# A change to a kernel

A Trainium2 kernel in raw Bass. Each change is traced through the code before it is run; then its result is given, and at the end why.

## The inputs

From the reference program:

~~~python
kernel_name = 'mk_flamingo_gated_d2_seqx_r8_06e8e5'
~~~

The reference program's inputs, by name, type and shape:

~~~text
x: float32 [32, 128, 128]
ctx_1024: float32 [32, 128, 128]
g_xattn: float32 [2]
g_ffn: float32 [2]
L0_xattn_Wq: float32 [128, 128]
L0_xattn_bq: float32 [128]
L0_xattn_Wk: float32 [128, 128]
L0_xattn_bk: float32 [128]
L0_xattn_Wv: float32 [128, 128]
L0_xattn_bv: float32 [128]
L0_xattn_Wo: float32 [128, 128]
L0_xattn_bo: float32 [128]
L0_ffn_Wg: float32 [128, 8]
L0_ffn_W1: float32 [8, 128, 256]
L0_ffn_W2: float32 [8, 256, 128]
L1_xattn_Wq: float32 [128, 128]
L1_xattn_Wkv: float32 [128, 256]
L1_ffn_gate_w: float32 [8, 128]
L1_ffn_w1: float32 [8, 128, 512]
L1_ffn_b1: float32 [8, 512]
L1_ffn_w2: float32 [8, 512, 128]
L1_ffn_b2: float32 [8, 128]
~~~

## The kernel

This version passes the check below. Parts that the changes do not touch are left out, as marked.

~~~python
from contextlib import ExitStack
import numpy as np
import concourse.bass as bass
from concourse import mybir
F32 = mybir.dt.float32
F16 = mybir.dt.float16
BF16 = mybir.dt.bfloat16
I32 = mybir.dt.int32
ALU = mybir.AluOpType
ACT = mybir.ActivationFunctionType
AX_X = mybir.AxisListType.X
P = 128
B = 32
D = 128
H = 16
HD = D // H
G = 4
J = 4
E = 8
T = B * P
PAIRS = B // 2
CAP = T // E
# ... lines 23 to 28 stand in the diff
LN_EPS = 1e-5
SHIFT = 16384.0
SCALE = (HD ** -0.5, D ** -0.5)
W1COLS = (HID[0], HID[1] + HID[1] // P)
WCOLS = (W1COLS[0] + HID[0], W1COLS[1] + HID[1] + D)
BITS = 2
CANDS = 2 ** BITS - 1
HIGH = 8
ROUNDS = 30 // BITS
# ... lines 38 to 44 left out
    first, delta = np.zeros((2, CANDS)), np.zeros((ROUNDS, CANDS))
    for phase, (t0, t1, unit) in enumerate(((0, HIGH, 2 ** LOW_BITS), (HIGH, ROUNDS, 1))):
# ... lines 47 to 49 left out
        first[phase] = sign * here[0]
# ... lines 51 to 56 left out
def constants():
    sign, limit, first, step, delta = search_tables()
    p = np.arange(P)[:, None]
    q = np.arange(P)[None, :]
    one = np.ones((P, 1))
    parts = [
# ... lines 63 to 70 left out
        ("segment8", one * (np.arange(E)[None, :] >= 0)),
        ("same_expert", p % E == q % E),
# ... lines 73 to 78 stand in the diff
        ("search_step", one * step.reshape(1, -1)),
        ("search_delta", one * delta.reshape(1, -1)),
# ... lines 81 to 89 left out
    rows = np.concatenate([tokens, tokens + T], axis=1).astype(np.int32)
    pads = np.zeros((2 * E * TILE, ROW), np.float32)
    pads[:, D] = PAD_ROW + np.arange(2 * E * TILE)
    pads[:, D + 3] = -1.0
    return at, np.concatenate(cols, axis=1), rows, pads
# ... lines 95 to 98 left out
        self.engine, self.sem, self.before, self.n = engine, sem, 0, 0
# ... lines 100 to 104 left out
    def link(self, instruction):
        instruction.then_inc(self.sem, 1)
        self.n += 1
        self.engine.wait_ge(self.sem, self.before + self.n)
class Pair:
    def __init__(self, layer, quarter, r):
        self.r, self.u = r, r % 2
        self.n = quarter + (PAIRS // 4) * layer
        self.p = quarter * 4 + r
        self.g = self.n * 4 + r
        self.h = self.n * 2 + r // 2
        self.b = self.p * 2
# ... lines 117 to 119 left out
        self.first, pairs = GROUPS[k]
        self.last = self.first + pairs - 1
        self.b, self.n = 2 * self.first, 2 * pairs
class Tile:
    def __init__(self, layer, i):
        self.i = i
        self.g = i + TILES[0] * layer
        self.u, self.t, self.f = self.g % 2, self.g % 3, self.g % 4
        self.banks = 1 + layer
# ... lines 129 to 136 stand in the diff
        def sb(name, shape, dt=F32):
            return ctx.enter_context(nc.sbuf_tensor(name, shape, dt))
        X = sb("X", [P, T])
        N = sb("N", [P, B, ROW])
        QS_N2 = sb("QS_N2", [P, 8 * H * P], F16)
        N2 = QS_N2[:, 0:2 * B * D].bitcast(F32).rearrange("p (b d) -> p b d", b=B)
        CONST = sb("CONST", [P, const_in.shape[1]])
        GATES = sb("GATES", [P, 4])
# ... lines 145 to 151 left out
        ROWS = sb("ROWS", [P, 2 * B], I32)
        WALL = sb("WALL", [P, E * max(WCOLS)])
# ... lines 154 to 163 left out
        RSTD_N = sb("RSTD_N", [P, 2, 2])
        OFFSET_N = sb("OFFSET_N", [P, 2, 2])
# ... lines 166 to 172 left out
        VA = sb("VA", [P, 4, 2, H, 32])
        MX = sb("MX", [P, 2, 32])
        MH = sb("MH", [32, 2, 2, P], F16)
        PT = sb("PT", [P, 2, H, P])
# ... lines 177 to 191 left out
        MASKG = sb("MASKG", [P, 2, 1 + NB, E], BF16)
        SHARE = sb("SHARE", [P, E], BF16)
        STARTF = sb("STARTF", [P, max(TILES)])
        PICK = sb("PICK", [P, 4, 2])
        PR = sb("PR", [P, B, E])
# ... lines 197 to 203 stand in the diff
        EX = sb("EX", [P, 8, E])
        PRT = PT[:, 0, 0:2, :].rearrange("p h q -> p (h q)")
# ... lines 206 to 215 left out
        THR = sb("THR", [P, E])
        SLOT = sb("SLOT", [P, 2, B], I32)
        NTM = max(TILES)
        TT = sb("TT", [P, 3, NTM, E])
        TV = sb("TV", [P, 4, NTM])
        TBL = sb("TBL", [P, 2, NTM], I32)
        CNTI = sb("CNTI", [P, E], I32)
        XG = PT[:, 0].rearrange("p h q -> p (h q)")[:, 0:6 * ROW].rearrange("p (u c w) -> p u c w", u=3, c=2)
        XGT = sb("XGT", [P, 2, TILE])
        META_ROW = sb("META_ROW", [P, 4, 2], I32)
# ... lines 226 to 232 stand in the diff
        (loaded, x_loaded, experts_loaded, cx0, cx1, x_stats, x_rstd, x_norm, front_t, front_kept, qk_done, hi_done, hl_done, v_done,
# ... lines 234 to 253 stand in the diff
            engine.sem_inc(settled, 1)
        def const(name):
            a, b = at[name]
            return CONST[:, a:b]
# ... lines 258 to 260 left out
        def pair_slots(layer, slot, entering=None):
            for p in range(-4, PAIRS + (3, 5)[layer]):
                if entering:
                    entering(p)
                slot(p, lambda d: Pair(layer, (p + d) // 4, (p + d) % 4) if 0 <= p + d < PAIRS else None)
# ... lines 266 to 268 left out
                    return Group(k)
        def tile_slots(layer, slot):
# ... lines 271 to 276 stand in the diff
            return X[:, pair.b * D:(pair.b + 2) * D].rearrange("p (c d) -> p c d", c=2)
        block = ctx.enter_context(nc.Block())
        @block.sync
        def _(sp):
            loads = [(CONST[:, :], const_in),
                     (X[:, 0:FIRST * D].rearrange("p (b d) -> p b d", b=FIRST), x_in[0:FIRST].rearrange("b p d -> p b d")),
                     (WSQ[:, :, :], wsq_in), (GATES[:, :], gates_in), (WG[:, :, :], wg_in), (VEC[:, :], vec_in)]
            assert len(loads) == LOADS
# ... lines 285 to 292 stand in the diff
                    sp.dma_start(WALL[:, cols], w1_in[:, cols]).then_inc(w_loaded, 16)
            AHEAD = (PAIRS, PAIRS + 1)
            def context(n):
                sp.wait_ge(qk_done, before(n.g - 1) if n.g not in AHEAD else PAIRS)
                sp.wait_ge(v_done, before(n.g - 3))
                sp.dma_start(CT[:, n.r, :], ctx_in[:, n.b * P:(n.b + 2) * P]).then_inc(CXS[n.u], 16)
            def attention_slot(p, pair):
                if a := pair(0):
                    sp.wait_ge(m_split, a.g + 1)
                    for part in range(2):
                        sp.dma_start(QS[96 + part:97 + part, a.r, :, :].rearrange("o h (c q) -> o (h c) q", c=2),
                                     MH[:, a.u, part, :]).then_inc(SHF[a.u], 16)
                if r := pair(2):
                    sp.wait_ge(WRITTEN[r.u], 48 * (r.h + 1))
                    sp.wait_ge(set_pool, 6)
                    sp.wait_ge(s_banks, before(8 * (r.g - 3)))
                    rows = spread[r.u, 0].rearrange("g j d s n -> j (d s) g n")
                    for j in range(J):
                        sp.dma_start(QS[24 * j:24 * j + 24, r.r, j:H:J, :], rows[j, :, :, :]).then_inc(SPREAD[r.u], 16)
                    sp.dma_start(KS[0:96, r.r, :, :], spread[r.u, 1].rearrange("g j d s n -> (j d s) g n")
                                 ).then_inc(SPREAD[r.u], 16)
                if (n := pair(4)) and n.g not in AHEAD:
                    context(n)
                if f := pair(3):
                    sp.wait_ge(SPREAD[f.u], 80 * f.h)
                    row = 3 * 2 * P
                    def write(part, queries, keys):
                        to = spread[f.u, 0, 0, 0, :, queries, :]
                        both = bass.AP(to.tensor, to.offset, [[row, P], [P * row + (keys - queries) * 2 * P, 2], [1, 2 * P]])
                        sp.dma_start(both, HL[:, f.u, part, :].rearrange("p (k n) -> p k n", k=2)).then_inc(WRITTEN[f.u], 16)
                    sp.wait_ge(hi_done, f.g + 1)
                    write(0, 1, 0)
# ... lines 325 to 365 stand in the diff
        @block.gpsimd
        def _(pool):
# ... lines 368 to 376 left out
            def attention_slot(layer):
# ... lines 378 to 386 stand in the diff
                        pool.wait_ge(x_norm, before(n.g - 1))
# ... lines 388 to 395 left out
                    if layer == 1 and a:
                        if d := group(1, p - 5):
# ... lines 398 to 407 stand in the diff
                        pool.wait_ge(n_copied, before(z.g - 1))
# ... lines 409 to 413 left out
                    if not a:
# ... lines 415 to 424 stand in the diff
                for k in range(len(GROUPS)):
                    d = Group(k)
                    turn = p - d.last - 5
                    if turn in (0, 1, 2):
                        count = 2 * d.n
# ... lines 430 to 449 stand in the diff
            act.wait_ge(loaded, 16 * LOADS)
# ... lines 451 to 522 left out
            def expert_layer(layer):
                if layer == 0:
                    act.wait_ge(shifted, 1)
                    nc.scalar.activation(PR[:, :, :], PR[:, :, :], ACT.Exp).then_inc(exp_e, 1)
                    for t in range(ROUNDS):
                        act.wait_ge(candidates, t + 2)
                        act.wait_ge(counted, t + 1)
                        nc.scalar.activation(HITS[:, CANDS - 1, :], PRT[:, :], ACT.Sign, bias=CAND[:, CANDS - 1:CANDS],
                                             accum_out=COUNT[:, CANDS - 1:CANDS]).then_inc(counted_act, 1)
# ... lines 532 to 537 stand in the diff
                        act.wait_ge(h_done, before(Tile(layer, a.i - 2).hb + a.banks) if a.i >= 2 else a.hb - a.i * a.banks)
                        nc.scalar.activation(XGT[:, a.u, :], bank[4 + a.u][:, 0:TILE], ACT.Copy).then_inc(xg_kept, 1)
# ... lines 540 to 557 left out
        def _(pe):
# ... lines 559 to 705 left out
            def expert_layer(layer):
                if layer == 0:
# ... lines 708 to 711 left out
                    for t in range(ROUNDS):
                        pe.wait_ge(mask_ready, t + 2)
                        pe.wait_ge(counted_act, t + 1)
# ... lines 715 to 725 stand in the diff
                hid = HID[layer]
# ... lines 727 to 733 stand in the diff
                        last.then_inc(xg_t, 1)
# ... lines 735 to 758 left out
        def _(dve):
# ... lines 760 to 767 left out
            V.tensor_copy(BEFORE[:, :], const("before")).then_inc(set_dve, 1)
            V.tensor_copy(ONES[:, :], const("ones")).then_inc(set_dve, 1)
            V.tensor_copy(SAME[:, :], const("same_expert")).then_inc(set_dve, 1)
# ... lines 771 to 777 stand in the diff
            V.tensor_scalar(out=BIAS[:, :], in0=VEC[:, 0:D], scalar1=GATES[:, 0:1], scalar2=None,
# ... lines 779 to 858 left out
            def attention_slot(layer):
                def slot(p, pair):
# ... lines 861 to 878 left out
                    if a:
# ... lines 880 to 882 left out
                        link(V.tensor_scalar(out=MH[:, a.u, 0, :], in0=top, scalar1=-1.0 / SHIFT, scalar2=None, op0=ALU.mult))
# ... lines 884 to 889 stand in the diff
                        dve.wait_ge(x_stats, n.g)
# ... lines 891 to 946 left out
            def over_b(x):
                return x.unsqueeze(2).broadcast_to([P, E, B])
            def over_e(x):
                return x.unsqueeze(1).broadcast_to([P, E, B])
            def by_row(x):
                return x.rearrange("p e b -> p b e")
            def tt(out, a, b, op):
                link(V.tensor_tensor(out=out, in0=a, in1=b, op=op))
            def ts(out, a, s1, op0, s2=None, op1=None):
                link(V.tensor_scalar(out=out, in0=a, scalar1=s1, scalar2=s2, op0=op0, **({"op1": op1} if op1 else {})))
# ... lines 957 to 986 stand in the diff
                reduce(ex[2], steps, ALU.add)
# ... lines 988 to 995 stand in the diff
                def over_i(x):
                    return x.unsqueeze(1).broadcast_to([P, n, E])
                tv = [TV[:, k, 0:n] for k in range(4)]
                tt(t0, idx, over_i(ex[4]), ALU.is_ge)
# ... lines 1000 to 1016 stand in the diff
                tt(tv[0], tv[0], tv[1], ALU.add)
                ts(tv[0], tv[0], float(WCOLS[layer]), ALU.mult)
                V.tensor_copy(TBL[:, 1, 0:n], tv[0]).then_inc(tables_ready, 1)
                dve.wait_ge(tables_ready, layer + 1)
            def probabilities(layer):
# ... lines 1022 to 1024 left out
                V.tensor_tensor(out=PR[:, :, :], in0=lg, in1=sm[0].unsqueeze(2).broadcast_to([P, B, E]),
                                op=ALU.subtract).then_inc(shifted, 1)
                dve.wait_ge(exp_e, layer + 1)
# ... lines 1028 to 1036 stand in the diff
                low_mask = (1 << LOW_BITS) - 1
                V.tensor_copy(NPASS[:, :], sm[1][:, 0:1]).then_inc(mask_ready, 1)
# ... lines 1039 to 1044 left out
                for t in range(ROUNDS):
# ... lines 1046 to 1068 left out
                    else:
                        link(found)
# ... lines 1071 to 1110 stand in the diff
                    dve.wait_ge(w_loaded, 16 * E)
                def slot(tile):
                    if a := tile(2):
                        if a.i >= 3:
                            dve.wait_ge(gelu_done, a.g - 2)
# ... lines 1116 to 1175 stand in the diff
    import concourse.bacc as bacc
    from concourse.bass_utils import run_bass_kernel_spmd
    f = lambda a: np.ascontiguousarray(a)
    over = lambda v: np.broadcast_to(np.asarray(v)[None, :], (P, v.shape[0]))
    at, const, rows, pads = constants()
# ... lines 1181 to 1209 left out
~~~

## The check

Each version is built for the chip and then run in the instruction-level simulator with its race detector on. The run must end, and the outputs must be finite and agree with the reference within bounds. A version can fail by a data race, a semaphore race, a deadlock, NaN or inf, wrong values, a read of memory that it has not written, or a refusal by the build. The simulator fills memory that was never written with NaN and refuses most reads of bytes that still belong to an earlier tile.

## Change 1, to the kernel above

~~~diff
--- before.py
+++ after.py
@@ -23,6 +23,7 @@
 HID = (256, 512)
 TILE = 256
 TILES = (T // TILE + E - 1, 2 * T // TILE + E - 1)
+BLOCKS = TILES[0] * (TILE // P)
 REG = T + TILE
 ROW = D + 4
 PAD_ROW = 2 * T
@@ -73,6 +74,10 @@
         ("segment_e", one * (np.arange(NB * E)[None, :] % E != 0)),
         ("region_share", one * (np.arange(E)[None, :] * (REG // P))),
         ("place", 2 * p + np.arange(2)[None, :]),
+        ("places", one * np.arange(P)[None, :]),
+        ("blocks", one * np.arange(BLOCKS)[None, :]),
+        ("batch", one * np.arange(B)[None, :]),
+        ("partition", one * p),
         ("search_sign", one * sign),
         ("search_limit", one * limit),
         ("search_first", one * first.reshape(1, -1)),
@@ -129,8 +134,10 @@
         self.hb = TILES[0] * layer + i * self.banks
 def program(nc, at, x_in, ctx_in, gates_in, wsq_in, wg_in, vec_in, w0_in, w1_in, const_in,
             rows_in, pads_in, out):
-    xs = [nc.dram_tensor(f"dispatched{k}", [E * REG + E * TILE, ROW], F32, kind="Internal").ap() for k in (0, 1)]
-    ys = [nc.dram_tensor(f"returned{k}", [PAD_ROW + T * k + 2 * E * TILE, D], F32, kind="Internal").ap() for k in (0, 1)]
+    normed = nc.dram_tensor("normed", [T, D], F32, kind="Internal").ap()
+    xs = nc.dram_tensor("dispatched", [E * REG + E * TILE, ROW], F32, kind="Internal").ap()
+    ys = [nc.dram_tensor(f"returned{k}", [rows, D], F32, kind="Internal").ap()
+          for k, rows in enumerate((TILES[0] * TILE, PAD_ROW + T + 2 * E * TILE))]
     spread = nc.dram_tensor("spread", [2, 2, G, J, HD, 3, 2 * P], F16, kind="Internal").ap()
     with ExitStack() as ctx:
         ctx.enter_context(nc.allow_low_precision(reason="counts up to 32 are exact in bfloat16"))
@@ -197,7 +204,11 @@
         RA = sb("RA", [P, E, B])
         RB = sb("RB", [P, E, B])
         RK = sb("RK", [P, E, B])
-        OH = sb("OH", [P, E, B])
+        RX = sb("RX", [P, 1 + E * B])
+        W0 = sb("W0", [P, B])
+        CUT = sb("CUT", [P, 2, B], I32)
+        LIST = sb("LIST", [P, BLOCKS], I32)
+        FIRST_IDS = sb("FIRST_IDS", [P, BLOCKS])
         MASK = sb("MASK", [P, E, B], BF16)
         SM = sb("SM", [P, 8, B])
         CN = sb("CN", [P, E], BF16)
@@ -226,7 +237,10 @@
         META_W = sb("META_W", [P, 4, 2])
         WR = XT_HL_WR[:, :].rearrange("p (u n) -> p u n", u=3)
         HT = sb("HT", [P, 2, HID[1] // P, TILE])
-        Y0 = PT[:, :, :, :].rearrange("p c h q -> p (c h q)").rearrange("p (b d) -> p b d", b=B)
+        YG = HT[:, :, :, :].rearrange("p u m n -> p (u m n)").rearrange("p (r c d) -> p r c d", r=8, c=2)
+        POS = HT[:, :, :, :].rearrange("p u m n -> p (u m n)").bitcast(BF16).rearrange("p (b n) -> p b n", b=B)
+        OWN = PT[:, 0, 8:16, :].rearrange("p h q -> p (h q)").bitcast(BF16)[:, 0:B * BLOCKS].rearrange("p (b n) -> p b n", b=B)
+        IDS = PT[:, 1].rearrange("p h q -> p (h q)").bitcast(BF16)[:, 0:2 * B * BLOCKS].rearrange("p (b k n) -> p b k n", b=B, k=2)
         YS = PT[:, 1].rearrange("p h q -> p (h q)")[:, 0:8 * D].rearrange("p (u c d) -> p u c d", u=4, c=2)
         bank = [ctx.enter_context(nc.psum_tensor(f"bank{k}", [P, 512], F32)) for k in range(8)]
         ST, MB, PF, PG, PA, PO = bank[0:2], bank[2:4], bank[4], bank[5], bank[6], bank[7]
@@ -234,20 +248,21 @@
          v_kept, written0, written1, spread0, spread1, m_banks, m_read, m_t, m_split, shift0, shift1, s_banks, exp_done,
          av_done, av_kept, o_t, o_kept, ok_t, ok_kept, wo_done, x_new, x_bias, bias_done, n_stats, n_rstd, n_copied, n_t,
          n_kept, lg_done, lg_kept, dve_own, pool_own, act_own, set_dve, set_pool, shifted, exp_e, lows_cut, lows_ready, candidates, counted_act,
-         mask_ready, counted, ranked, tables_ready, copied, scattered, pads, xg0, xg1, xg2, w_loaded, w_kept, meta,
-         xg_t, xg_kept, h_done, gelu_done, y_done, y_kept, sc0, sc1, sc2, sc3, yl0, yl1, yl2, yl3, combined, stored,
+         mask_ready, own, ids_p, ids_b, positions, listed, list_ready, normed_kept, counted, ranked, tables_ready, scattered, pads, xg0, xg1, xg2, w_loaded, w_kept, meta,
+         xg_t, xg_kept, h_done, gelu_done, y_done, y_kept, sc0, sc1, sc2, sc3, yl0, yl1, yl2, yl3, xa0, xa1, xa2, so0, so1, so2, so3, yg0, yg1, yg2, yg3, combined, stored,
          settled, g_shift, g_exp, g_mask, g_rank, g_read, g_sum, g_slot, g_weight) = (
             ctx.enter_context(nc.semaphore(n)) for n in """loaded x_loaded experts_loaded cx0 cx1 x_stats x_rstd x_norm front_t
             front_kept qk_done hi_done hl_done v_done v_kept written0 written1 spread0 spread1 m_banks m_read m_t m_split
             shift0 shift1 s_banks exp_done av_done av_kept o_t o_kept ok_t ok_kept wo_done x_new x_bias bias_done
             n_stats n_rstd n_copied n_t n_kept lg_done lg_kept dve_own pool_own act_own set_dve set_pool
-            shifted exp_e lows_cut lows_ready candidates counted_act mask_ready counted ranked tables_ready copied scattered pads xg0 xg1 xg2 w_loaded w_kept
-            meta xg_t xg_kept h_done gelu_done y_done y_kept sc0 sc1 sc2 sc3 yl0 yl1 yl2 yl3 combined stored settled
+            shifted exp_e lows_cut lows_ready candidates counted_act mask_ready own ids_p ids_b positions listed list_ready normed_kept counted ranked tables_ready scattered pads xg0 xg1 xg2 w_loaded w_kept
+            meta xg_t xg_kept h_done gelu_done y_done y_kept sc0 sc1 sc2 sc3 yl0 yl1 yl2 yl3 xa0 xa1 xa2 so0 so1 so2 so3 yg0 yg1 yg2 yg3 combined stored settled
             g_shift g_exp g_mask g_rank g_read g_sum g_slot g_weight""".split())
         WRITTEN, SPREAD = (written0, written1), (spread0, spread1)
         SHF, CXS, XGS = (shift0, shift1), (cx0, cx1), (xg0, xg1, xg2)
         SC = (sc0, sc1, sc2, sc3)
         YL = (yl0, yl1, yl2, yl3)
+        XA, SO, YGS = (xa0, xa1, xa2), (so0, so1, so2, so3), (yg0, yg1, yg2, yg3)
         def before(count):
             return max(count, 0) if isinstance(count, int) else count
         def settle(engine):
@@ -271,6 +286,17 @@
             n = TILES[layer]
             for i in range(-2, n + 1):
                 slot(lambda d: Tile(layer, i + d) if 0 <= i + d < n else None)
+        def await_rows(engine, a):
+            if a.g < TILES[0]:
+                engine.wait_ge(XA[a.t], 32 * (a.g // 3 + 1))
+            else:
+                engine.wait_ge(XGS[a.t], 16 * (a.g // 3 + 1 - len(range(a.t, TILES[0], 3))))
+        def await_results(engine, a):
+            turns, first = a.g // 4, len(range(a.f, TILES[0], 4))
+            if turns > first:
+                engine.wait_ge(SC[a.f], 32 * (turns - first))
+            elif turns:
+                engine.wait_ge(SO[a.f], 16 * turns)
         def batch(pair, c):
             return X[:, (pair.b + c) * D:(pair.b + c + 1) * D]
         def two(pair):
@@ -285,8 +311,8 @@
             for to, of in loads:
                 sp.dma_start(to, of).then_inc(loaded, 16)
             def padding(p):
-                if p in (0, 1):
-                    sp.dma_start(xs[p][E * REG:, :], pads_in[E * TILE:, :]).then_inc(pads, 16)
+                if p == 0:
+                    sp.dma_start(xs[E * REG:, :], pads_in[E * TILE:, :]).then_inc(pads, 16)
             def matrices(p):
                 if 2 <= p < 2 + E:
                     cols = slice((p - 2) * WCOLS[1], (p - 1) * WCOLS[1])
@@ -325,41 +351,45 @@
                     write(0, 2, 1)
                     sp.wait_ge(hl_done, f.g + 1)
                     write(1, 0, 2)
-            def expert_layer(layer):
-                sp.wait_ge(tables_ready, layer + 1)
+                if (y := pair(-3)) and y.g < PAIRS:
+                    sp.wait_ge(n_copied, y.g + 1)
+                    sp.dma_start(normed[y.b * P:(y.b + 2) * P, :].rearrange("(c p) d -> p c d", p=P),
+                                 N[:, y.b:y.b + 2, 0:D]).then_inc(normed_kept, 16)
+            def first_experts():
+                for i in range(TILES[0]):
+                    a = Tile(0, i)
+                    sp.wait_ge(y_kept, a.g + 1)
+                    sp.dma_start(ys[0][i * TILE:(i + 1) * TILE, :].rearrange("(c p) d -> p c d", p=P), YS[:, a.f, :, :]).then_inc(SO[a.f], 16)
+                for k in range(2):
+                    context(Pair(1, 0, k))
+            def second_experts():
+                sp.wait_ge(tables_ready, 2)
                 for e in range(E):
                     r = sp.value_load(CNTI[0:1, e:e + 1], min_val=0, max_val=T)
-                    sp.dma_start(xs[layer][bass.ds(r + e * REG, TILE), :],
+                    sp.dma_start(xs[bass.ds(r + e * REG, TILE), :],
                                  pads_in[e * TILE:(e + 1) * TILE, :]).then_inc(pads, 16)
-                sp.wait_ge(pads, 16 * (2 + E * (layer + 1)))
-                sp.wait_ge(scattered, 16 * B * (1, 3)[layer])
-                for i in range(TILES[layer]):
-                    a = Tile(layer, i)
-                    if a.g >= 3:
-                        sp.wait_ge(xg_t, a.g - 2)
-                        sp.wait_ge(meta, a.g - 2)
+                sp.wait_ge(pads, 16 * (1 + E))
+                sp.wait_ge(scattered, 16 * B * 2)
+                for i in range(TILES[1]):
+                    a = Tile(1, i)
+                    sp.wait_ge(xg_t, a.g - 2)
+                    sp.wait_ge(meta, before(i - 2))
                     r = sp.value_load(TBL[0:1, 0, i:i + 1], min_val=0, max_val=E * REG + (E - 1) * TILE)
                     sp.dma_start(XG[:, a.t, :, :],
-                                 xs[layer][bass.ds(r, TILE), :].rearrange("(p c) w -> p c w", c=2)).then_inc(XGS[a.t], 16)
-                if layer == 0:
-                    for k in range(2):
-                        context(Pair(1, 0, k))
+                                 xs[bass.ds(r, TILE), :].rearrange("(p c) w -> p c w", c=2)).then_inc(XGS[a.t], 16)
                 for r in range(4):
-                    sp.wait_ge(SC[r], 32 * len(range(r, TILES[0] + TILES[1] * layer, 4)))
+                    sp.wait_ge(SC[r], 32 * len([g for g in range(TILES[0], TILES[0] + TILES[1]) if g % 4 == r]))
                 for k in range(4):
                     b = slice(8 * k, 8 * k + 8)
-                    y = ys[layer].rearrange("(b p) d -> p b d", p=P)
-                    if layer == 0:
-                        sp.dma_start(Y0[:, b, :], y[:, b, :]).then_inc(YL[k], 16)
-                    else:
-                        sp.dma_start(N[:, b, 0:D], y[:, B + 8 * k:B + 8 * k + 8, :]).then_inc(YL[k], 16)
-                        sp.dma_start(N2[:, b, 0:D], y[:, b, :]).then_inc(YL[k], 16)
+                    y = ys[1].rearrange("(b p) d -> p b d", p=P)
+                    sp.dma_start(N[:, b, 0:D], y[:, B + 8 * k:B + 8 * k + 8, :]).then_inc(YL[k], 16)
+                    sp.dma_start(N2[:, b, 0:D], y[:, b, :]).then_inc(YL[k], 16)
             pair_slots(0, attention_slot, padding)
-            expert_layer(0)
+            first_experts()
             pair_slots(1, attention_slot, matrices)
-            expert_layer(1)
+            second_experts()
             for k in range(4):
-                sp.wait_ge(combined, 4 + k + 1)
+                sp.wait_ge(combined, PAIRS + k + 1)
                 sp.dma_start(out[8 * k:8 * k + 8].rearrange("b p d -> p b d"),
                              X[:, 8 * k * D:(8 * k + 8) * D].rearrange("p (b d) -> p b d", b=8)).then_inc(stored, 16)
             sp.wait_ge(stored, 64)
@@ -378,9 +408,13 @@
                 def slot(p, pair):
                     n, a, z = pair(4), pair(0), pair(-2)
                     todo = stores(p) if layer == 1 else []
+                    if layer == 1:
+                        for ahead in (4, 5) if p == -4 else (5,):
+                            if g := pair(ahead):
+                                gather_results(g)
                     if layer == 1 and a and not group(1, p - 5):
                         for k, b in todo[0:1]:
-                            dispatch(1, k, b)
+                            dispatch(k, b)
                         todo = todo[1:]
                     if n:
                         pool.wait_ge(x_stats, n.g + 1)
@@ -398,10 +432,10 @@
                             pool.wait_ge(g_weight, d.k + 1)
                         for unit, (k, b) in zip((3, 4, 5, 6), todo):
                             pool.wait_ge(s_banks, 8 * a.g - 4 + unit + 1)
-                            dispatch(1, k, b)
+                            dispatch(k, b)
                     if layer == 1 and p == PAIRS + 1:
                         for k, b in todo[0:4]:
-                            dispatch(1, k, b)
+                            dispatch(k, b)
                         todo = todo[4:]
                     if z:
                         pool.wait_ge(n_stats, z.g + 1)
@@ -415,10 +449,16 @@
                         if d := group(layer, p - 5):
                             pool.wait_ge(g_weight, d.k + 1)
                         for k, b in todo:
-                            dispatch(1, k, b)
+                            dispatch(k, b)
                 return slot
-            def dispatch(layer, k, b):
-                pool.indirect_dma_start(xs[layer][:, :], bass.IndirectOffsetOnAxis(ap=SLOT[:, k, b:b + 1], axis=0),
+            def gather_results(g):
+                if g.p >= 8:
+                    pool.wait_ge(combined, g.p - 7)
+                for c in range(2):
+                    pool.indirect_dma_start(YG[:, g.p % 8, c, :], None, ys[0][:, :],
+                                            bass.IndirectOffsetOnAxis(ap=SLOT[:, 0, g.b + c:g.b + c + 1], axis=0)).then_inc(YGS[g.r], 16)
+            def dispatch(k, b):
+                pool.indirect_dma_start(xs[:, :], bass.IndirectOffsetOnAxis(ap=SLOT[:, k, b:b + 1], axis=0),
                                         N[:, b, :], None).then_inc(scattered, 16)
             def stores(p):
                 todo = []
@@ -430,20 +470,32 @@
                         ends = (0, 2, 7, 12) if d.n == 6 else (0, count, count, count)
                         todo += [(i % 2, d.b + i // 2) for i in range(ends[turn], ends[turn + 1])]
                 return todo
-            def expert_layer(layer):
-                if layer == 0:
-                    pool.wait_ge(copied, 1)
-                    for b in range(B):
-                        dispatch(0, 0, b)
-                for i in range(TILES[layer]):
-                    a = Tile(layer, i)
+            def first_experts():
+                pool.wait_ge(own, 1)
+                nc.gpsimd.tensor_tensor(out=IDS[:, :, 1, :], in0=OWN[:, :, :], in1=const("batch").unsqueeze(2).broadcast_to([P, B, BLOCKS]),
+                                        op=ALU.mult).then_inc(ids_b, 1)
+                pool.wait_ge(normed_kept, 16 * PAIRS)
+                pool.wait_ge(list_ready, 1)
+                for i in range(TILES[0]):
+                    a = Tile(0, i)
+                    if a.g >= 3:
+                        pool.wait_ge(xg_t, a.g - 2)
+                    for c in range(2):
+                        pool.indirect_dma_start(XG[:, a.t, c, 0:D], None, normed[:, :],
+                                                bass.IndirectOffsetOnAxis(ap=LIST[:, 2 * i + c:2 * i + c + 1], axis=0)).then_inc(XA[a.t], 16)
+                for r in range(4):
+                    pool.wait_ge(SO[r], 16 * len(range(r, TILES[0], 4)))
+            def second_experts():
+                for i in range(TILES[1]):
+                    a = Tile(1, i)
                     pool.wait_ge(y_kept, a.g + 1)
                     for c in range(2):
-                        pool.indirect_dma_start(ys[layer][:, :], bass.IndirectOffsetOnAxis(ap=META_ROW[:, a.f, c:c + 1], axis=0),
+                        pool.indirect_dma_start(ys[1][:, :], bass.IndirectOffsetOnAxis(ap=META_ROW[:, a.f, c:c + 1], axis=0),
                                                 YS[:, a.f, c, :], None).then_inc(SC[a.f], 16)
-            for layer in range(2):
-                pair_slots(layer, attention_slot(layer))
-                expert_layer(layer)
+            pair_slots(0, attention_slot(0))
+            first_experts()
+            pair_slots(1, attention_slot(1))
+            second_experts()
         @block.scalar
         def _(act):
             chain = Chain(act, act_own)
@@ -532,6 +584,8 @@
                         if t == 0:
                             act.wait_ge(lows_cut, 1)
                             nc.scalar.activation(LOWS[:, :], LOW_I[:, :], ACT.Copy).then_inc(lows_ready, 1)
+                    act.wait_ge(own, 1)
+                    nc.scalar.activation(IDS[:, :, 0, :], OWN[:, :, :], ACT.Copy, scale=const("partition")).then_inc(ids_p, 1)
                 def slot(tile):
                     if a := tile(1):
                         act.wait_ge(xg_t, a.g + 1)
@@ -715,11 +769,19 @@
                         nc.tensor.matmul(PO[:, 0:CANDS], SAME[:, :], COUNT[:, :], start=True, stop=True).then_inc(counted, 1)
                     pe.wait_ge(mask_ready, ROUNDS + 2)
                     transpose(PF[:, 0:E], FOUND[0:E, 2:3].bitcast(F32).broadcast_to([E, P]), E).then_inc(counted, 1)
-                    pe.wait_ge(mask_ready, ROUNDS + 3)
+                    pe.wait_ge(mask_ready, ROUNDS + 4)
                     nc.tensor.matmul(PO[:, 0:E], ONES[:, :], CN[:, :], start=True, stop=True)
                     rank()
-                    pe.wait_ge(mask_ready, ROUNDS + 4)
+                    pe.wait_ge(mask_ready, ROUNDS + 5)
                     rank()
+                    pe.wait_ge(ids_p, 1)
+                    pe.wait_ge(ids_b, 1)
+                    for b in range(B):
+                        if b % (B // 4) == 0:
+                            pe.wait_ge(positions, 4 * b // B + 1)
+                        last = nc.tensor.matmul(PA[:, 0:2 * BLOCKS], POS[:, b, :], IDS[:, b, :, :].rearrange("p k n -> p (k n)"),
+                                                start=(b == 0), stop=(b == B - 1))
+                    last.then_inc(listed, 1)
                 else:
                     pe.wait_ge(g_mask, len(GROUPS) + 1)
                     nc.tensor.matmul(PG[:, 0:E], ONES[:, :], MASKG[:, len(GROUPS) % 2, 0, :], start=True, stop=True).then_inc(ranked, 1)
@@ -727,7 +789,7 @@
                 M = hid // P
                 def slot(tile):
                     if a := tile(1):
-                        pe.wait_ge(XGS[a.t], 16 * (a.g // 3 + 1))
+                        await_rows(pe, a)
                         pe.wait_ge(xg_kept, before(a.g - 1))
                         for c in range(2):
                             last = transpose(bank[4 + a.u][:, c * P:(c + 1) * P], XG[:, a.t, c, 0:D])
@@ -771,7 +833,8 @@
             V.tensor_copy(SHARE[:, :], const("region_share")).then_inc(set_dve, 1)
             V.memset(MASKG[:, 0, 0, :], 0.0).then_inc(set_dve, 1)
             V.memset(N[:, :, D:ROW], 0.0).then_inc(set_dve, 1)
-            dve.wait_ge(set_dve, 8)
+            V.memset(RX[:, 0:1], 0.0).then_inc(set_dve, 1)
+            dve.wait_ge(set_dve, 9)
             dve.wait_ge(act_own, 1)
             dve.wait_ge(bias_done, 1)
             link(V.tensor_tensor(out=VEC[:, 0:D], in0=PO[:, 0:D], in1=VEC[:, 0:D], op=ALU.add))
@@ -884,6 +947,13 @@
                         V.scalar_tensor_tensor(out=MH[:, a.u, 1, :], in0=top, scalar=-1.0 / SHIFT,
                                                in1=MH[:, a.u, 0, :], op0=ALU.mult, op1=ALU.subtract).then_inc(m_split, 1)
                     routing(0)
+                    if n and layer == 1:
+                        dve.wait_ge(YGS[n.r], 32 * (n.p // 4 + 1))
+                        for c in range(2):
+                            last = V.scalar_tensor_tensor(out=batch(n, c), in0=YG[:, n.p % 8, c, :], scalar=W0[:, n.b + c:n.b + c + 1],
+                                                          in1=batch(n, c), op0=ALU.mult, op1=ALU.add)
+                        last.then_inc(combined, 1)
+                        dve.wait_ge(combined, n.p + 1)
                     maxima(1)
                     if n:
                         dve.wait_ge(x_norm, before(n.g - 1))
@@ -957,30 +1027,22 @@
             def reduce(out, a, op):
                 link(V.tensor_reduce(out=out, in_=a, op=op, axis=AX_X))
             pr = PR[:, :, :].rearrange("p b e -> p e b")
-            ra, rb, rk, oh = RA[:, :, :], RB[:, :, :], RK[:, :, :], OH[:, :, :]
+            ra, rb, rk, mask = RA[:, :, :], RB[:, :, :], RK[:, :, :], MASK[:, :, :]
             sm = [SM[:, k, :] for k in range(8)]
             ex = [EX[:, k, :] for k in range(8)]
             less = over_b(const("expert_less_e"))
-            def first_best(values, best, to):
+            def first_best(values, best):
                 reduce(best, by_row(values), ALU.max)
                 tt(rb, values, over_e(best), ALU.is_ge)
                 tt(rb, rb, less, ALU.mult)
                 reduce(sm[7], by_row(rb), ALU.min)
-                tt(to, less, over_e(sm[7]), ALU.is_equal)
+                V.tensor_tensor(out=mask, in0=less, in1=over_e(sm[7]), op=ALU.is_equal).then_inc(mask_ready, 1)
             def ranks(n):
                 dve.wait_ge(ranked, n)
-                link(V.tensor_tensor_scan(out=rk.rearrange("p e b -> p (e b)"), data0=const("segment"), data1=PG[:, 0:E * B],
-                                          initial=0.0, op0=ALU.mult, op1=ALU.add))
-                link(V.tensor_copy(ex[1], RK[:, :, B - 1]))
-                tt(rk.rearrange("p e b -> p (e b)"), rk.rearrange("p e b -> p (e b)"), PG[:, 0:E * B], ALU.subtract)
-                tt(rk.rearrange("p e b -> p (e b)"), rk.rearrange("p e b -> p (e b)"), PF[:, 0:E * B], ALU.add)
-            def slot_of(choice, k):
-                tt(rb, choice, rk, ALU.mult)
-                reduce(sm[6], by_row(rb), ALU.add)
-                link(V.tensor_copy(SLOT[:, k, :], sm[6]))
-            def tables(layer):
-                n = TILES[layer]
-                link(V.tensor_copy(CNTI[:, :], ex[1]))
+                link(V.tensor_tensor_scan(out=RX[:, 1:E * B], data0=PG[:, 0:E * B - 1], data1=const("segment")[:, 1:E * B],
+                                          initial=0.0, op0=ALU.add, op1=ALU.mult))
+                tt(rk.rearrange("p e b -> p (e b)"), RX[:, 0:E * B], PF[:, 0:E * B], ALU.add)
+            def starts():
                 steps = TT[:, 0, :, :].rearrange("p i e -> p (i e)")[:, 0:2 * E * E].rearrange("p (e k) -> p e k", e=E)
                 tt(steps, ex[1].unsqueeze(2).broadcast_to([P, E, 2 * E]),
                    const("tile_steps").unsqueeze(1).broadcast_to([P, E, 2 * E]), ALU.is_gt)
@@ -988,8 +1050,8 @@
                 link(V.tensor_tensor_scan(out=ex[3], data0=const("segment8"), data1=ex[2], initial=0.0,
                                           op0=ALU.mult, op1=ALU.add))
                 tt(ex[4], ex[3], ex[2], ALU.subtract)
-                ts(ex[5], ex[4], -float(TILE), ALU.mult)
-                tt(ex[5], ex[5], const("expert_region"), ALU.add)
+            def tables(layer):
+                n = TILES[layer]
                 index = const("tile_index")[:, 0:n]
                 t0, t1 = TT[:, 0, 0:n, :], TT[:, 1, 0:n, :]
                 idx = index.unsqueeze(2).broadcast_to([P, n, E])
@@ -1000,17 +1062,21 @@
                 tt(t1, over_i(ex[3]), idx, ALU.is_gt)
                 tt(t0, t0, t1, ALU.mult)
                 reduce(tv[1], t0, ALU.add)
-                tt(t1, t0, over_i(ex[5]), ALU.mult)
-                reduce(tv[0], t1, ALU.add)
-                spare = ex[3][:, E - 1:E]
-                ts(spare, spare, -float(TILE), ALU.mult, float(E * REG), ALU.add)
-                ts(tv[2], tv[1], -1.0, ALU.mult, 1.0, ALU.add)
-                ts(tv[2], tv[2], spare, ALU.mult)
-                tt(tv[0], tv[0], tv[2], ALU.add)
-                ts(tv[2], index, float(TILE), ALU.mult)
-                tt(tv[0], tv[0], tv[2], ALU.add)
-                link(V.tensor_copy(TBL[:, 0, 0:n], tv[0]))
-                link(V.tensor_copy(STARTF[:, 0:n], tv[0]))
+                if layer == 1:
+                    link(V.tensor_copy(CNTI[:, :], ex[1]))
+                    ts(ex[5], ex[4], -float(TILE), ALU.mult)
+                    tt(ex[5], ex[5], const("expert_region"), ALU.add)
+                    tt(t1, t0, over_i(ex[5]), ALU.mult)
+                    reduce(tv[0], t1, ALU.add)
+                    spare = ex[3][:, E - 1:E]
+                    ts(spare, spare, -float(TILE), ALU.mult, float(E * REG), ALU.add)
+                    ts(tv[2], tv[1], -1.0, ALU.mult, 1.0, ALU.add)
+                    ts(tv[2], tv[2], spare, ALU.mult)
+                    tt(tv[0], tv[0], tv[2], ALU.add)
+                    ts(tv[2], index, float(TILE), ALU.mult)
+                    tt(tv[0], tv[0], tv[2], ALU.add)
+                    link(V.tensor_copy(TBL[:, 0, 0:n], tv[0]))
+                    link(V.tensor_copy(STARTF[:, 0:n], tv[0]))
                 tt(t1, t0, over_i(const("expert_less_e")), ALU.mult)
                 reduce(tv[0], t1, ALU.add)
                 ts(tv[1], tv[1], float(E), ALU.mult)
@@ -1028,9 +1094,6 @@
                 reduce(sm[0], PR[:, :, :], ALU.add)
                 link(V.reciprocal(sm[1], sm[0]))
                 tt(PR[:, :, :], PR[:, :, :], sm[1].unsqueeze(2).broadcast_to([P, B, E]), ALU.mult)
-            def fill(buffer, k, weight):
-                link(V.tensor_copy(buffer[:, :, D], ROWS[:, k * B:(k + 1) * B]))
-                link(V.tensor_copy(buffer[:, :, D + 1], weight))
             def route_by_experts():
                 sign, limit = const("search_sign"), const("search_limit")
                 first, step, delta = (const("search_" + n).rearrange("p (t m) -> p t m", m=CANDS) for n in ("first", "step", "delta"))
@@ -1071,40 +1134,56 @@
                         link(V.tensor_copy(FOUND[:, 1:2], CAND[:, 0:1]))
                         V.tensor_tensor(out=FOUND[:, 2:3], in0=FOUND[:, 0:1], in1=FOUND[:, 1:2], op=ALU.bitwise_or).then_inc(mask_ready, 1)
                 dve.wait_ge(counted, ROUNDS + 2)
-                thr = THR[:, :]
-                link(V.tensor_copy(thr, PF[:, 0:E]))
-                tt(ra, pr, over_b(thr), ALU.is_gt)
-                tt(oh, pr, over_b(thr), ALU.is_equal)
-                link(V.tensor_copy(MASK[:, :, :], oh))
+                thr = over_b(PF[:, 0:E])
+                V.tensor_tensor(out=mask, in0=pr, in1=thr, op=ALU.is_equal).then_inc(mask_ready, 1)
+                tt(ra, pr, thr, ALU.is_gt)
                 V.tensor_reduce(out=CN[:, :], in_=ra, op=ALU.add, axis=AX_X).then_inc(mask_ready, 1)
                 ranks(1)
                 ts(ex[0], PO[:, 0:E], -1.0, ALU.mult, float(CAP), ALU.add)
                 tt(rk, rk, over_b(ex[0]), ALU.is_lt)
-                tt(oh, oh, rk, ALU.mult)
-                tt(ra, ra, oh, ALU.add)
+                tt(rk, mask, rk, ALU.mult)
+                tt(ra, ra, rk, ALU.add)
                 reduce(sm[2], by_row(ra), ALU.max)
-                ts(sm[2], sm[2], -1.0, ALU.mult, 1.0, ALU.add)
-                tt(rb, ra, over_e(sm[2]), ALU.max)
-                tt(rk, pr, rb, ALU.mult)
-                ts(rb, rb, -1.0, ALU.add)
-                tt(rk, rk, rb, ALU.add)
-                first_best(rk, sm[3], oh)
-                V.tensor_copy(MASK[:, :, :], oh).then_inc(mask_ready, 1)
+                tt(rb, ra, over_e(sm[2]), ALU.subtract)
+                link(V.scalar_tensor_tensor(out=rk, in0=rb, scalar=2.0, in1=pr, op0=ALU.mult, op1=ALU.add))
+                first_best(rk, sm[3])
                 ranks(2)
-                tt(rk, rk, over_b(const("expert_region")), ALU.add)
-                slot_of(oh, 0)
-                fill(N, 0, sm[3])
+                tt(ex[1], RX[:, 0:E * B].rearrange("p (e b) -> p e b", e=E)[:, :, B - 1], PG[:, B - 1:E * B:B], ALU.add)
+                starts()
+                ts(ex[5], ex[4], float(TILE), ALU.mult)
+                tt(rk, rk, over_b(ex[5]), ALU.add)
+                tt(rb, mask, rk, ALU.mult)
+                reduce(sm[6], by_row(rb), ALU.add)
+                link(V.tensor_copy(SLOT[:, 0, :], sm[6]))
+            def list_tokens():
+                block, place = CUT[:, 0, :], CUT[:, 1, :]
+                link(V.tensor_scalar(out=block, in0=SLOT[:, 0, :], scalar1=7, scalar2=None, op0=ALU.arith_shift_right))
+                link(V.tensor_scalar(out=place, in0=SLOT[:, 0, :], scalar1=P - 1, scalar2=None, op0=ALU.bitwise_and))
+                link(V.tensor_copy(SM[:, 4:6, :], CUT[:, :, :]))
+                V.tensor_tensor(out=OWN[:, :, :], in0=const("blocks").unsqueeze(1).broadcast_to([P, B, BLOCKS]),
+                                in1=sm[4].unsqueeze(2).broadcast_to([P, B, BLOCKS]), op=ALU.is_equal).then_inc(own, 1)
+                part = B // 4
+                for k in range(4):
+                    V.tensor_tensor(out=POS[:, part * k:part * (k + 1), :], in0=const("places").unsqueeze(1).broadcast_to([P, part, P]),
+                                    in1=sm[5][:, part * k:part * (k + 1)].unsqueeze(2).broadcast_to([P, part, P]),
+                                    op=ALU.is_equal).then_inc(positions, 1)
+                link(V.tensor_scalar(out=W0[:, :], in0=sm[3], scalar1=GATES[:, 2:3], scalar2=None, op0=ALU.mult))
+                dve.wait_ge(listed, 1)
+                link(V.tensor_copy(FIRST_IDS[:, :], PA[:, 0:BLOCKS]))
+                V.scalar_tensor_tensor(out=LIST[:, :], in0=PA[:, BLOCKS:2 * BLOCKS], scalar=float(P), in1=FIRST_IDS[:, :],
+                                       op0=ALU.mult, op1=ALU.add).then_inc(list_ready, 1)
+                link(V.tensor_copy(N[:, :, D], ROWS[:, 0:B]))
             def expert_layer(layer):
                 if layer == 0:
                     probabilities(layer)
                     dve.wait_ge(experts_loaded, 32)
                     dve.wait_ge(n_copied, PAIRS)
                     route_by_experts()
-                    link(V.tensor_copy(ex[6], ex[1]))
-                    V.tensor_copy(ex[7], ex[6]).then_inc(copied, 1)
+                    list_tokens()
                 else:
                     dve.wait_ge(ranked, 3)
                     link(V.tensor_copy(ex[1], PG[:, 0:E]))
+                    starts()
                 tables(layer)
                 W, hid = WCOLS[layer], HID[layer]
                 if layer == 1:
@@ -1116,60 +1195,51 @@
                             dve.wait_ge(h_done, Tile(layer, a.i - 3).hb + a.banks)
                         r = dve.value_load(TBL[0:1, 1, a.i:a.i + 1], min_val=0, max_val=(E - 1) * W)
                         V.tensor_copy(WR[:, a.t, 0:W1COLS[layer]], WALL[:, bass.ds(r, W1COLS[layer])]).then_inc(w_kept, 1)
-                    if a := tile(1):
-                        dve.wait_ge(XGS[a.t], 16 * (a.g // 3 + 1))
-                        if a.g >= 4:
-                            dve.wait_ge(SC[a.f], 32 * (a.g // 4))
+                    if (a := tile(1)) and layer == 1:
+                        await_rows(dve, a)
+                        await_results(dve, a)
+                        dve.wait_ge(meta, a.i)
                         row = XG[:, a.t, :, :]
-                        if layer == 0:
-                            V.tensor_copy(META_ROW[:, a.f, :], row[:, :, D])
-                            V.tensor_copy(META_W[:, a.f, :], row[:, :, D + 1]).then_inc(meta, 1)
-                        else:
-                            dve.wait_ge(meta, a.g)
-                            is_first, is_second, w1, w2 = (PICK[:, k, :] for k in range(4))
-                            link(V.scalar_tensor_tensor(out=is_first, in0=row[:, :, D + 3], scalar=STARTF[:, a.i:a.i + 1],
-                                                        in1=const("place"), op0=ALU.subtract, op1=ALU.is_equal))
-                            V.tensor_tensor(out=w1, in0=is_first, in1=row[:, :, D + 1], op=ALU.mult)
-                            link(V.tensor_scalar(out=is_second, in0=is_first, scalar1=-1.0, scalar2=1.0, op0=ALU.mult, op1=ALU.add))
-                            V.scalar_tensor_tensor(out=META_ROW[:, a.f, :], in0=is_second, scalar=float(T), in1=row[:, :, D],
-                                                   op0=ALU.mult, op1=ALU.add)
-                            link(V.tensor_tensor(out=w2, in0=is_second, in1=row[:, :, D + 2], op=ALU.mult))
-                            V.tensor_tensor(out=META_W[:, a.f, :], in0=w1, in1=w2, op=ALU.add).then_inc(meta, 1)
-                    if a := tile(-1):
+                        is_first, is_second, w1, w2 = (PICK[:, k, :] for k in range(4))
+                        link(V.scalar_tensor_tensor(out=is_first, in0=row[:, :, D + 3], scalar=STARTF[:, a.i:a.i + 1],
+                                                    in1=const("place"), op0=ALU.subtract, op1=ALU.is_equal))
+                        V.tensor_tensor(out=w1, in0=is_first, in1=row[:, :, D + 1], op=ALU.mult)
+                        link(V.tensor_scalar(out=is_second, in0=is_first, scalar1=-1.0, scalar2=1.0, op0=ALU.mult, op1=ALU.add))
+                        V.scalar_tensor_tensor(out=META_ROW[:, a.f, :], in0=is_second, scalar=float(T), in1=row[:, :, D],
+                                               op0=ALU.mult, op1=ALU.add)
+                        link(V.tensor_tensor(out=w2, in0=is_second, in1=row[:, :, D + 2], op=ALU.mult))
+                        V.tensor_tensor(out=META_W[:, a.f, :], in0=w1, in1=w2, op=ALU.add).then_inc(meta, 1)
+                    if (a := tile(-1)) and layer == 0:
                         dve.wait_ge(y_done, a.g + 1)
-                        dve.wait_ge(meta, a.g + 1)
+                        await_results(dve, a)
+                        V.tensor_copy(YS[:, a.f, :, :].rearrange("p c d -> p (c d)"), bank[6 + a.u][:, 0:2 * D]).then_inc(y_kept, 1)
+                    if (a := tile(-1)) and layer == 1:
+                        dve.wait_ge(y_done, a.g + 1)
+                        dve.wait_ge(meta, a.i + 1)
                         y = bank[6 + a.u][:, 0:2 * D].rearrange("p (c d) -> p c d", c=2)
-                        if layer == 1:
-                            r = dve.value_load(TBL[0:1, 1, a.i:a.i + 1], min_val=0, max_val=(E - 1) * W)
-                            link(V.tensor_tensor(out=YS[:, a.f, :, :], in0=y,
-                                                 in1=WALL[:, bass.ds(r + (W - D), D)].unsqueeze(1).broadcast_to([P, 2, D]), op=ALU.add))
-                            y = YS[:, a.f, :, :]
+                        r = dve.value_load(TBL[0:1, 1, a.i:a.i + 1], min_val=0, max_val=(E - 1) * W)
+                        link(V.tensor_tensor(out=YS[:, a.f, :, :], in0=y,
+                                             in1=WALL[:, bass.ds(r + (W - D), D)].unsqueeze(1).broadcast_to([P, 2, D]), op=ALU.add))
                         for c in range(2):
-                            last = V.tensor_scalar(out=YS[:, a.f, c, :], in0=y[:, c], scalar1=META_W[:, a.f, c:c + 1],
+                            last = V.tensor_scalar(out=YS[:, a.f, c, :], in0=YS[:, a.f, c, :], scalar1=META_W[:, a.f, c:c + 1],
                                                    scalar2=None, op0=ALU.mult)
                         last.then_inc(y_kept, 1)
                 tile_slots(layer, slot)
-            def combine(layer, k):
+            def combine(k):
                 rows = slice(8 * k, 8 * k + 8)
                 x = X[:, 8 * k * D:(8 * k + 8) * D].rearrange("p (b d) -> p b d", b=8)
-                dve.wait_ge(YL[k], (16, 48)[layer])
-                if layer == 1:
-                    link(V.tensor_tensor(out=N2[:, rows, 0:D], in0=N2[:, rows, 0:D], in1=N[:, rows, 0:D], op=ALU.add))
-                V.scalar_tensor_tensor(out=x, in0=N2[:, rows, 0:D] if layer else Y0[:, rows, :], scalar=GATES[:, 2 + layer:3 + layer],
-                                       in1=x, op0=ALU.mult, op1=ALU.add).then_inc(combined, 1)
-                dve.wait_ge(combined, 4 * layer + k + 1)
+                dve.wait_ge(YL[k], 32)
+                link(V.tensor_tensor(out=N2[:, rows, 0:D], in0=N2[:, rows, 0:D], in1=N[:, rows, 0:D], op=ALU.add))
+                V.scalar_tensor_tensor(out=x, in0=N2[:, rows, 0:D], scalar=GATES[:, 3:4], in1=x, op0=ALU.mult, op1=ALU.add).then_inc(combined, 1)
             def rest_of_x(p):
                 if p == 0:
                     dve.wait_ge(x_loaded, 16)
-            def first_layer_result(p):
-                if p < 0:
-                    combine(0, p + 4)
             pair_slots(0, attention_slot(0), rest_of_x)
             expert_layer(0)
-            pair_slots(1, attention_slot(1), first_layer_result)
+            pair_slots(1, attention_slot(1))
             expert_layer(1)
             for k in range(4):
-                combine(1, k)
+                combine(k)
 def kernel(x, ctx_1024, g_xattn, g_ffn, L0_xattn_Wq, L0_xattn_bq, L0_xattn_Wk, L0_xattn_bk, L0_xattn_Wv, L0_xattn_bv,
            L0_xattn_Wo, L0_xattn_bo, L0_ffn_Wg, L0_ffn_W1, L0_ffn_W2, L1_xattn_Wq, L1_xattn_Wkv, L1_ffn_gate_w, L1_ffn_w1,
            L1_ffn_b1, L1_ffn_w2, L1_ffn_b2):
~~~

### Trace

1. Hunks in order.
 - `BLOCKS` = 46, since `TILES[0]` = 4096/256 + 7 = 23.
 - Four new constants: 128 + 46 + 32 + 1 = 207 columns.
 - DRAM gains `normed`; `xs` becomes one tensor; `ys[0]` shrinks to 23·256 rows.
 - `OH` goes. `RX`, `W0`, `CUT`, `LIST`, `FIRST_IDS` come. Views `YG` and `POS` lie over `HT`; `OWN` and `IDS` over `PT`.
 - Semaphores: `copied` out; `own`, `ids_p`, `ids_b`, `positions`, `listed`, `list_ready`, `normed_kept`, `xa*`, `so*`, `yg*` in.
 - `await_rows` and `await_results` are added.
 - SP stores `normed`, and stores layer 0 results linearly.
 - Pool gathers tokens and results in place of scattering.
 - ACT and Pool make `IDS`; PE makes the list in `PA`.
 - DVE: new ranks, `starts`, `list_tokens`, and a per-pair combine.

2. Views. `HT` is 2·4·256 = 2048 fp32, or 4096 bf16. `POS` needs 32·128 = 4096 and `YG` needs 8·2·128 = 2048, so both fit exactly. `OWN` needs 1472 of the 2048 bf16 in `PT[:, 0, 8:16, :]`. `XG` ends at fp32 element 792 of that half and `PRT` at 256, both below 1024, so neither meets `OWN`. `IDS` needs 2944 of 4096 bf16. SBUF growth: 1028+128+256+184+184+828−1024 = 1584 bytes; the total cannot be formed from the printed lines.

3. Names. The tuple and the string were compared over the altered runs, `mask_ready own … normed_kept counted ranked` and `yl3 xa0 … yg3 combined`. They agree. 18 names enter and one leaves.

4. `mask_ready`. It reaches ROUNDS+2 at FOUND; the tie mask makes +3, `CN` +4, `first_best` +5. PE waits +2, +4, +5. Can PE overwrite `PF` while `thr` is being read from it? `rank()` follows +4, and `CN` reads the linked `ra`, so both reads of `PF` are finished. Is `mask` read early by DVE? `tt(rk, mask, rk…)` follows the wait on `ranked`, which PE signals only after those counts.

5. Ranks. The new scan gives (state + PG[j−1])·segment[j], zero at each j%32 = 0: an exclusive prefix. `RX[:, 0:1]` is set by the memset under `set_dve` 9. The old code formed inclusive minus PG plus PF, the same number. The total `ex[1]` is last RX plus last PG, shapes [P, 8]. Each of these instructions has one PSUM input, as the Trainium skill demands of VectorE.

6. Choice. `rk` = 2·(ra−max)+pr. With a choice made, chosen entries stay pr and the others fall to pr−2. With none, every entry is pr. Hence `sm[3]` and the argmax match the old code.

7. The list. `ex[5]` = first tile·256, and SLOT adds the rank, so slots are unique and below 5888; slot>>7 is below 46. PE sums POSᵀ·IDS over 32 batches into 92 columns of `PA`: column n holds the partition and 46+n the batch. All values are at most 127, exact in bf16. `LIST` = batch·128+partition, the layout stored by `normed[...]"(c p) d -> p c d"`. Unused places give 0, a valid row whose result is never gathered.
 `positions` waits at b = 0, 8, 16, 24 are 1 to 4, against four increments. ACT uses Copy with a [P, 1] scale; the Trainium skill says scale may be a pointer operand. Pool's multiply touches SBUF only.

8. Is all of `normed` written first? `y = pair(-3)`, p to 18, so y.p ends at 15: 16 stores. Pool waits 256. At slot p SP waits for a pair that ACT copies in its own slot p, and the printed lines show no cycle. DVE writes `N[:, :, D]`, bytes the store does not read.

9. `XA`. Tile 0 waits 32, tile 3 waits 64, tile 22 (t=1) waits 256; two gathers per tile feed it. Reuse waits `xg_t` a.g−2, so tile g−3 has been transposed. PE reads only columns 0:D, which the gathers fill. Layer 0 no longer reads the metadata columns.
 PE's transposes reuse banks 4 and 5, last read as PF and PG. They follow XA, which follows `list_ready`, which follows those reads. Bank 6 is likewise read as `PA` before `list_ready`.

10. `YS`. Tile 4 waits SO[0] 16; tile 22 (f=2, turns 5) waits 80. In layer 1, g=23 has f=3, turns 5, first 5: SO[3] 80. g=27 has turns 6 > 5: SC[3] 32. `await_results` stands before META writes at tile(1), ahead of the later YS write. Does YS overwrite IDS early? The first `y_done` lies behind `listed`.

11. `XGS` in layer 1: g=23, t=2 gives 16·(8−7)=16; g=24 gives 16·(9−8); g=25 the same. `meta` now counts layer 1 alone: `a.i` and `a.i + 1` agree, and SP's `before(i - 2)` covers reuse of XG three tiles later. `pads` = 1+8 DMAs, and the wait is 144. `scattered` is 64 DMAs, wait 1024. YL takes two DMAs, wait 32.

12. Result gather. At p=−4 Pool gathers pairs 0 and 1, then pair p+5 per slot. Each pair makes 32 on `YGS[r]`, and DVE waits 32·(n.p//4+1). Could pairs 0 and 4 be in flight on one semaphore? Pair 4 is issued at p=−1, after Pool's x_stats waits for pairs up to 2, including pair 0, so no. Pair 8 reuses slot 0 and waits `combined` 1. Before the first gather Pool has waited for every SO: all stores landed and all layer 0 HT reads ended through y_done. Layer 1 gelu writes HT after the last combine, behind DVE's own weight copies.

13. Does layer 1 overwrite `SLOT` before the gather? Routing of a pair needs its new X, and that follows the YGS wait. W0 is separate from the reused `SM`. The two combine instructions are followed by `dve.wait_ge(combined, n.p + 1)` before the printed `x_stats` wait. The statistics themselves, and ACT's attention lines, are left out.
 ACT's layer 1 exponentials overwrite PT only after X exists, hence after SO and every XG read. Final stores wait PAIRS+1 to PAIRS+4, matching 16+4 increments.

14. Column D of N for layer 1 is still written by `link(V.tensor_copy(N[:, :, D], ROWS[:, 0:B]))`. The layer 1 weight columns come from left-out lines. `CNTI`, `STARTF` and TBL row 0 are written only in layer 1, and the printed reads are there too. `starts()` precedes both `tables` calls.

15. No fault follows from the printed lines. The riskiest new access is the gather into `YG` over `HT` from `ys[0]`; `pool.wait_ge(SO[r], …)` closes it at its start and the YGS and `combined` waits close its reuse. What remains open is the builder's acceptance of the integer shift and of Copy with a pointer scale, and the left-out attention lines. The forecast is a pass.

Verdict before the run: it passes the check (chance of passing: 82 in 100).

### Result

The version passed the check.

## Why change 1 passed

A near version read memory that it had not written, or went out of bounds:

~~~text
RuntimeError: Attempt to read data for sbuf tensor CN (id: 70) accessed memory that's uninitialized
~~~

From that version to this one (the hunks that bear on the fault; 13 others are left out):

~~~diff
--- before.py
+++ after.py
@@ -765,8 +770,8 @@
                     pe.wait_ge(mask_ready, ROUNDS + 2)
                     transpose(PF[:, 0:E], FOUND[0:E, 2:3].bitcast(F32).broadcast_to([E, P]), E).then_inc(counted, 1)
-                    pe.wait_ge(mask_ready, ROUNDS + 3)
+                    pe.wait_ge(mask_ready, ROUNDS + 4)
                     nc.tensor.matmul(PO[:, 0:E], ONES[:, :], CN[:, :], start=True, stop=True)
                     rank()
-                    pe.wait_ge(mask_ready, ROUNDS + 4)
+                    pe.wait_ge(mask_ready, ROUNDS + 5)
                     rank()
                     pe.wait_ge(ids_p, 1)
@@ -1132,5 +1137,4 @@
                 thr = over_b(PF[:, 0:E])
                 V.tensor_tensor(out=mask, in0=pr, in1=thr, op=ALU.is_equal).then_inc(mask_ready, 1)
-                dve.wait_ge(mask_ready, ROUNDS + 3)
                 tt(ra, pr, thr, ALU.is_gt)
                 V.tensor_reduce(out=CN[:, :], in_=ra, op=ALU.add, axis=AX_X).then_inc(mask_ready, 1)
~~~

The change puts a new increment in front of an old one. `V.tensor_tensor(out=mask, in0=pr, in1=thr, op=ALU.is_equal).then_inc(mask_ready, 1)` now follows FOUND, whose count is ROUNDS + 2. The tie mask therefore takes ROUNDS + 3, and the `CN` reduction moves to ROUNDS + 4. `first_best` ends at ROUNDS + 5.

PE keeps pace: `pe.wait_ge(mask_ready, ROUNDS + 4)` stands before the matmul that reads `CN[:, :]`, and `pe.wait_ge(mask_ready, ROUNDS + 5)` before the second `rank()`.

The near version already had the extra increment, but PE still waited for ROUNDS + 3 and ROUNDS + 4. The mask alone met the first wait, while DVE still had `tt(ra, pr, thr, ALU.is_gt)` and the reduction to do. The message, "sbuf tensor CN ... uninitialized", names that operand and matches. The DVE wait on ROUNDS + 3, dropped in this version, only ordered DVE behind its own mask and held PE back from nothing.

The rule comes from the code: a wait on a running count must count every increment up to its producer. On a chip the same early read could take stale bytes for `CN` (not run); the engines synchronise only through semaphores, as the Trainium skill states. The kernel before the change was safe because `CN` itself made ROUNDS + 3.

The trace in hindsight. The forecast was right. Step 4 decided it: it numbered the mask, `CN` and `first_best` increments +3, +4 and +5 and set them against PE's waits, which is the place where the near version failed. Step 12 rested partly on left-out lines: where `x_stats` is incremented, and the gelu writes to `HT`. Steps 13 and 14 also leaned on left-out attention lines and the layer 1 weight columns. The pass settles for this build and simulator the doubts left open in step 15, the integer shift and Copy with a pointer scale; it settles nothing about the chip.

To carry over. When a change adds an increment to a semaphore used as a running count, renumber every later increment and check each wait on another engine against the producer it is meant to cover.
